# A change to a kernel

A Trainium2 kernel in raw Bass. Each change is traced through the code before it is run; then its result is given, and at the end why.

## The inputs

From the reference program:

~~~python
kernel_name = 'mk_seq_postln_d1_jaxref_r8_56b916'
_drawn_inputs = setup_inputs
def setup_inputs(seed: int=0):
    np.random.seed(seed)
    _w = jnp.asarray
    def _L0_attn_setup():
        import jax, jax.numpy as jnp
        import numpy as np
        D_MODEL = 256
        N_QUERY = 4
        N_HEAD = 8
        D_HEAD = D_MODEL // (N_QUERY * N_HEAD)
        D_KV = D_HEAD * N_HEAD
        BATCH, SEQ = (2, 256)
        key = jax.random.key(seed)
        ks = jax.random.split(key, 5)
        w_scale = 1.0 / np.sqrt(D_MODEL).astype(np.float32)
        x = jax.random.normal(ks[0], (BATCH, SEQ, D_MODEL), jnp.float32)
        Wq = jax.random.normal(ks[1], (D_MODEL, D_MODEL), jnp.float32) * w_scale
        Wk = jax.random.normal(ks[2], (D_KV, D_MODEL), jnp.float32) * w_scale
        Wv = jax.random.normal(ks[3], (D_KV, D_MODEL), jnp.float32) * w_scale
        memory = jax.random.normal(ks[4], (D_KV, D_KV), jnp.float32) * 0.02
        memory_norm = jnp.ones((D_KV, 1), jnp.float32)
        memory_weight = jnp.ones((1,), jnp.float32)
        return dict(x=x, Wq=Wq, Wk=Wk, Wv=Wv, memory=memory, memory_norm=memory_norm, memory_weight=memory_weight)
    _L0_attn_in = _L0_attn_setup()
    def _L0_ffn_setup():
        import jax, jax.numpy as jnp
        import numpy as np
        D_MODEL = 256
        D_EXPERT = 1024
        EPS = 1e-08
        def ternary_quant(w):
            scale = jnp.mean(jnp.abs(w)) + EPS
            q = jnp.clip(jnp.round(w / scale), -1.0, 1.0) * scale
            return w + jax.lax.stop_gradient(q - w)
        key = jax.random.key(seed)
        k_x, k_up, k_gate, k_down = jax.random.split(key, 4)
        std_in = 1.0 / np.sqrt(D_MODEL)
        std_exp = 1.0 / np.sqrt(D_EXPERT)
        return {'x': jax.random.normal(k_x, (4, 256, D_MODEL), dtype=jnp.float32), 'W_up': jax.random.normal(k_up, (D_EXPERT, D_MODEL), dtype=jnp.float32) * std_in, 'W_gate': jax.random.normal(k_gate, (D_EXPERT, D_MODEL), dtype=jnp.float32) * std_in, 'W_down': jax.random.normal(k_down, (D_MODEL, D_EXPERT), dtype=jnp.float32) * std_exp}
    _L0_ffn_in = _L0_ffn_setup()
    _d = {'L0_attn_x': _L0_attn_in['x'], 'L0_attn_Wq': _L0_attn_in['Wq'], 'L0_attn_Wk': _L0_attn_in['Wk'], 'L0_attn_Wv': _L0_attn_in['Wv'], 'L0_attn_memory': _L0_attn_in['memory'], 'L0_attn_memory_norm': _L0_attn_in['memory_norm'], 'L0_attn_memory_weight': _L0_attn_in['memory_weight'], 'L0_ffn_W_up': _L0_ffn_in['W_up'], 'L0_ffn_W_gate': _L0_ffn_in['W_gate'], 'L0_ffn_W_down': _L0_ffn_in['W_down']}
    _x0 = _d['L0_attn_x']
    _d['L0_attn_x'] = jax.random.normal(jax.random.fold_in(jax.random.key(seed), 1), (2, 1024, 256), dtype=_x0.dtype)
    del _x0
    return _d
def setup_inputs(seed=0):
    import zlib
    import numpy as np
    out = dict(_drawn_inputs(seed))
    spreads = {'L0_attn_memory_norm': (1.0, 0.2)}
    factors = {}
    for name, (base, spread) in spreads.items():
        noise = np.random.default_rng([zlib.crc32(name.encode()), seed]).standard_normal(out[name].shape)
        drawn = base * np.exp(spread * noise) if base else spread * noise
        out[name] = jnp.asarray(drawn.astype(out[name].dtype))
    for name, factor in factors.items():
        out[name] = (out[name] * factor).astype(out[name].dtype)
    return out
~~~

## The kernel

This version passes the check below. Parts that the changes do not touch are left out, as marked.

~~~python
from contextlib import ExitStack
import concourse.bass as bass
from concourse import mybir
F32 = mybir.dt.float32
BF16 = mybir.dt.bfloat16
FP16 = mybir.dt.float16
ALU = mybir.AluOpType
ACT = mybir.ActivationFunctionType
AX = mybir.AxisListType
P = 128
BATCH, SEQ, DM = 2, 1024, 256
NQ, NH, DH = 4, 8, 8
DKV = NH * DH
DE = 1024
SCALE = float(1.0 / (DH ** 0.5))
LN_EPS = 1e-5
Q_EPS = 1e-8
PIECES = 3
HALF = 512
CHUNKS = BATCH * SEQ // HALF
TPC = HALF // P
KC = DM // P
PROD_ROWS = PIECES * PIECES * DH
MAX_ROW = 96
ROWS = MAX_ROW + PIECES
TB = SEQ // P
HG = 4
ITERS = (SEQ // HALF) * NQ
QUADS = 4 * ITERS
TILES = TB * HG
PAIRS = HG * TPC
PSLOTS = 16
VW = 32
ER = DE // P
CONSTS = 9
FINE = 2.0 ** -11
def attention_ffn_kernel(nc, x, Wq, Wk, Wv, memory, memory_norm, memory_weight, W_up, W_gate, W_down, out):
    with ExitStack() as ctx:
        def sb(name, shape, dt=F32):
            return ctx.enter_context(nc.sbuf_tensor(name, shape, dt))
        def sem(name):
            return ctx.enter_context(nc.semaphore(name))
        xr = sb("xr", [P, BATCH * SEQ // P, DM])
# ... lines 44 to 49 left out
        identf = sb("identf", [P, P])
# ... lines 51 to 57 left out
        w1 = sb("w1", [P, 4])
        wraw = sb("wraw", [P, 3, DM])
        WT = sb("WT", [P, KC, 3 * P])
        memd = sb("memd", [P, 130])
        pcs = [sb(f"pcs{j}", [P, PIECES, HALF], BF16) for j in range(3)]
        rest = [sb(f"rest{j}", [P, HALF]) for j in range(3)]
        elu_e = [sb(f"elu_e{j}", [P, HALF]) for j in range(2)]
        sig = [sb(f"sig{j}", [P, HALF]) for j in range(2)]
        amem = sb("amem", [P, 2, DM])
        rmem = sb("rmem", [P, 2, 4])
        xT = prob[:, 0:4, :].rearrange("p (k c) s -> p k c s", k=KC)
        fraw = sb("fraw", [P, ER * DM])
        tern = sb("tern", [P, 3, ER * DM], BF16)
        tneg = sb("tneg", [P, ER * DM], BF16)
        wsum = sb("wsum", [P, 3])
# ... lines 73 to 86 left out
        coarse = sb("coarse", [P, 1])
        zc = fraw[:, 0:KC * HALF].rearrange("p (k s) -> p k s", k=KC)
        ps = ctx.enter_context(nc.psum_tensor("ps", [P, 8, HALF], F32))
        DOWN_BANKS = (4, 7)
        ACC, MISC_SLOT, SEL0 = 7, 12, 64
        MISC = 4 + MISC_SLOT % 3
        def slot_of(t):
            return t + (t >= MISC_SLOT)
        qd = nc.dram_tensor("q_pieces", (PIECES, BATCH, ITERS, DKV, HALF), BF16, kind="Internal").ap()
        kd = nc.dram_tensor("k_pieces", (PIECES, BATCH, DKV, SEQ), BF16, kind="Internal").ap()
        x_in = [sem(f"x_in{c}") for c in range(CHUNKS)]
        zero_rows = sem("zero_rows")
        memd_zero, w_in, mem_in, mw_in = sem("memd_zero"), sem("w_in"), sem("mem_in"), sem("mw_in")
        ident_ready, const_ready = sem("ident_ready"), sem("const_ready")
        wt_ready, wt_copied = sem("wt_ready"), sem("wt_copied")
        xt_ready, xt_copied = sem("xt_ready"), sem("xt_copied")
        proj_ready, hi_done, v_done = sem("proj_ready"), sem("hi_done"), sem("v_done")
        rest_done, mid_done, lo_done = sem("rest_done"), sem("mid_done"), sem("lo_done")
        neg_done, exp_done, em_done, sig_done = sem("neg_done"), sem("exp_done"), sem("em_done"), sem("sig_done")
        pc_out = [sem(f"pc_out{j}") for j in range(3)]
        mem_ready, mem_scaled, xr_done = sem("mem_ready"), sem("mem_scaled"), sem("xr_done")
        w_step, rm_step = sem("w_step"), sem("rm_step")
        kop_in = [sem(f"kop_in{b}") for b in range(BATCH)]
# ... lines 110 to 113 left out
        score_b, prob_done, pv_done = sem("score_b"), sem("prob_done"), sem("pv_done")
        acc_saved, sel_ready, rden_done, sel_used = sem("acc_saved"), sem("sel_ready"), sem("rden_done"), sem("sel_used")
        f_in, fsum_done, fsum_all, fscale_step = sem("f_in"), sem("fsum_done"), sem("fsum_all"), sem("fscale_step")
# ... lines 117 to 119 left out
        z_done, zt_ready, zhi_done, zrest_done, zp_done = sem("z_done"), sem("zt_ready"), sem("zhi_done"), sem("zrest_done"), sem("zp_done")
# ... lines 121 to 125 left out
        f_dram = [W_up.rearrange("(p r) d -> p (r d)", r=ER), W_gate.rearrange("(p r) d -> p (r d)", r=ER),
                  W_down.rearrange("(c p) e -> p c e", p=P)]
        def fraw_to(w):
            return fraw[:, :].rearrange("p (c e) -> p c e", c=KC) if w == 2 else fraw[:, :]
        def at(i, c, k):
            return i + (c + k) // 4, (c + k) % 4
        def is_last(i):
            return isinstance(i, int) and i == ITERS - 1
        def chunk(g):
            b, hs = g % 2, g // 2
            return b, hs, slice(TB * b + TPC * hs, TB * b + TPC * (hs + 1))
        def zbank(g, kc):
            return (2 if g == 0 else 5) + kc
        def is_first(i, c):
            return isinstance(i, int) and 4 * i + c == 0
        def exists(i, c, k):
            return not isinstance(i, int) or 4 * i + c + k < QUADS
        def all_quads(eng, quad):
# ... lines 144 to 152 left out
        def _(sp):
# ... lines 154 to 163 left out
            def load_qop(i, c):
                b, hg = c // 2, c % 2
                for a in range(PIECES):
                    src = qd[a, b, i, hg * HG * DH:(hg + 1) * HG * DH, :].rearrange("(h d) s -> d h s", d=DH)
                    for k in range(PIECES):
                        r = DH * (PIECES * a + k)
                        sp.dma_start(qop[r:r + DH, c, :, :], src).then_inc(qop_in[c], 16)
            for ch in range(CHUNKS):
                b, hs = ch // 2, ch % 2
                for j in range(3):
# ... lines 174 to 177 left out
                    else:
                        dst = kd[:, b, :, hs * HALF:(hs + 1) * HALF].rearrange("a f s -> f a s")
                        sp.dma_start(dst, pcs[2][0:DKV, :, :]).then_inc(pc_out[j], 16)
                if ch == 0:
                    sp.wait_ge(zero_rows, 2)
                    sp.wait_ge(pc_out[0], 16)
                    load_qop(0, 0)
                    load_qop(0, 1)
                if ch == 2:
                    sp.wait_ge(pc_out[0], 16 * 3)
                    load_qop(0, 2)
                if hs == 1:
                    sp.wait_ge(pc_out[2], 16 * (ch + 1))
                    for k in range(PIECES):
                        src = kd[k, b].rearrange("(h d) t -> d h t", d=DH)
                        for a in range(PIECES):
                            r = DH * (PIECES * a + k)
                            sp.dma_start(kop[r:r + DH, b, :, :], src).then_inc(kop_in[b], 16)
            for j in range(2):
                sp.wait_ge(pc_out[j], 16 * CHUNKS)
            def move_max(i, c):
                sp.wait_ge(mt_copied, 4 * i + c + 1)
                for a in range(PIECES):
                    sp.dma_start(qop[MAX_ROW + a:MAX_ROW + a + 1, c, :, :].rearrange("o h s -> o (h s)"),
                                 mrow[PAIRS * a:PAIRS * (a + 1), c % 2, :]).then_inc(mrow_in[c], 16)
            def quad(i, c):
                if exists(i, c, 3):
                    sp.wait_ge(score_b, TILES * (4 * i + c))
                    load_qop(*at(i, c, 3))
                if exists(i, c, 1):
                    move_max(*at(i, c, 1))
# ... lines 209 to 217 left out
        def _(pool):
# ... lines 219 to 236 left out
            def add_mem(ch):
                for st in range(TPC):
                    n = TPC * ch + st
                    pool.wait_ge(mem_scaled, n + 1)
                    pool.tensor_tensor(xr[:, n, :], xr[:, n, :], amem[:, n % 2, :], ALU.add).then_inc(xr_done, 1)
            for ch in range(CHUNKS):
                for j in range(3):
                    np_ = P if j < 2 else DKV
                    pool.wait_ge(mid_done, 3 * ch + j + 1)
                    pool.tensor_tensor(pcs[j][0:np_, 2, :], rest[j][0:np_, :], pcs[j][0:np_, 1, :], ALU.subtract).then_inc(lo_done, 1)
                for j in range(2):
                    pool.wait_ge(exp_done, 2 * ch + j + 1)
                    pool.tensor_scalar(elu_e[j][:, :], elu_e[j][:, :], -1.0, None, ALU.add).then_inc(em_done, 1)
                if ch:
                    add_mem(ch - 1)
            add_mem(CHUNKS - 1)
            def split_max(i, c):
                q = 4 * i + c
                if not (isinstance(i, int) and q < 2):
                    pool.wait_ge(mt_ready, q - 1)
                pool.wait_ge(max_done, PAIRS * (q + 1))
                m, pc = mx[:, c % 2, :], mpc[:, c % 2, :]
                pool.tensor_tensor(pc[:, 0:PAIRS], m, zeros[:, :], ALU.add).then_inc(split_step, 1)
                pool.wait_ge(split_step, 4 * q + 1)
                pool.tensor_tensor(mrest[:, :], m, pc[:, 0:PAIRS], ALU.subtract).then_inc(split_step, 1)
# ... lines 262 to 273 left out
            def quad(i, c):
                if exists(i, c, 1):
                    split_max(*at(i, c, 1))
                if isinstance(i, int) and i == 0 and c > 0:
                    if c == 1:
                        pool.wait_ge(fscale_step, 3)
                    ternary(c - 1)
# ... lines 281 to 300 left out
        def _(act):
            act.dma_start(fraw_to(0), f_dram[0]).then_inc(f_in, 16)
            for kc in range(KC):
                act.wait_ge(wt_ready, kc + 1)
                nc.scalar.activation(WT[:, kc, :], ps[:, kc, 0:3 * P], ACT.Copy).then_inc(wt_copied, 1)
            for ch in range(CHUNKS):
                b, hs = ch // 2, ch % 2
                for kc in range(KC):
                    act.wait_ge(xt_ready, KC * ch + kc + 1)
                    if ch >= 2:
                        act.wait_ge(proj_ready, 4 * (ch - 1))
                    nc.scalar.activation(xT[:, kc, ch % 2, :], ps[:, kc, :], ACT.Copy).then_inc(xt_copied, 1)
                for j in range(3):
                    np_ = P if j < 2 else DKV
                    act.wait_ge(proj_ready, 4 * ch + j + 1)
                    if ch:
                        act.wait_ge(pc_out[j], 16 * ch)
                    nc.scalar.activation(pcs[j][0:np_, 0, :], ps[0:np_, 2 + j, :], ACT.Copy).then_inc(hi_done, 1)
                for j in range(3):
                    np_ = P if j < 2 else DKV
                    act.wait_ge(rest_done, 3 * ch + j + 1)
                    nc.scalar.activation(pcs[j][0:np_, 1, :], rest[j][0:np_, :], ACT.Copy).then_inc(mid_done, 1)
                    if j < 2:
                        if ch:
                            act.wait_ge(sig_done, 2 * (ch - 1) + j + 1)
                        nc.scalar.activation(elu_e[j][:, :], ps[:, 2 + j, :], ACT.Relu, scale=-1.0).then_inc(neg_done, 1)
                act.wait_ge(proj_ready, 4 * ch + 4)
                act.wait_ge(const_ready, CONSTS)
                nc.scalar.activation(vop[:, b, hs * TPC:(hs + 1) * TPC, :, 0:DH],
                                     ps[:, 5, 0:TPC * DKV].rearrange("p (t h d) -> p t h d", t=TPC, h=NH),
                                     ACT.Copy).then_inc(v_done, 1)
                for j in range(2):
                    act.wait_ge(neg_done, 2 * ch + j + 1)
                    nc.scalar.activation(elu_e[j][:, :], elu_e[j][:, :], ACT.Exp, scale=-1.0).then_inc(exp_done, 1)
                if ch == 0:
                    act.wait_ge(mw_in, 16)
                    nc.scalar.activation(w1[:, 1:2], w1[:, 0:1], ACT.Exp, scale=-1.0).then_inc(w_step, 1)
            for w in range(3):
                act.wait_ge(f_in, 16 * (w + 1))
                nc.scalar.activation(tern[:, w, :], fraw[:, :], ACT.Abs, accum_out=wsum[:, w:w + 1]).then_inc(fsum_done, 1)
                act.wait_ge(fsum_done, w + 1)
                if w < 2:
                    act.dma_start(fraw_to(w + 1), f_dram[w + 1]).then_inc(f_in, 16)
            act.dma_start(fraw_to(0), f_dram[0]).then_inc(f_in2, 16)
            def high_pieces(g):
                for kc in range(KC):
                    act.wait_ge(zt_ready, KC * g + kc + 1)
                    if g >= 2:
                        act.wait_ge(gate_ready, ER * (g - 1))
                    nc.scalar.activation(zp[:, g % 2, 0, kc, :], ps[:, zbank(g, kc), :], ACT.Copy).then_inc(zhi_done, 1)
            def save_acc(i, c):
# ... lines 352 to 384 left out
        def _(dve):
# ... lines 386 to 388 left out
            def memory_weight_sigmoid():
                dve.wait_ge(w_step, 1)
                v.tensor_scalar(w1[:, 1:2], w1[:, 1:2], 1.0, None, ALU.add).then_inc(w_step, 1)
                dve.wait_ge(w_step, 2)
                v.reciprocal(w1[:, 2:3], w1[:, 1:2]).then_inc(w_step, 1)
                dve.wait_ge(w_step, 3)
                v.tensor_scalar(w1[:, 3:4], w1[:, 2:3], -1.0, 1.0, ALU.mult, ALU.add).then_inc(w_step, 1)
            def scale_mem(ch):
                for st in range(TPC):
                    n = TPC * ch + st
                    num = ps[:, 6 + n % 2, 0:260].rearrange("p (f c) -> p f c", f=2)
                    dve.wait_ge(mem_ready, n + 1)
                    rm = rmem[:, n % 2, :].rearrange("p (f m) -> p f m", f=2)
                    v.reciprocal(rm, num[:, :, P:P + 2]).then_inc(rm_step, 1)
                    dve.wait_ge(rm_step, 2 * n + 1)
                    v.tensor_scalar(rmem[:, n % 2, :], rmem[:, n % 2, :], w1[:, 2:3], None, ALU.mult).then_inc(rm_step, 1)
                    dve.wait_ge(rm_step, 2 * n + 2)
                    if n >= 2:
                        dve.wait_ge(xr_done, n - 1)
                    v.tensor_tensor(amem[:, n % 2, :].rearrange("p (f m k) -> p f m k", f=2, m=2),
                                    num[:, :, 0:P].rearrange("p f (m k) -> p f m k", m=2),
                                    rm.unsqueeze(3).broadcast_to([P, 2, 2, DKV]), ALU.mult).then_inc(mem_scaled, 1)
            for ch in range(CHUNKS):
                for j in range(3):
                    np_ = P if j < 2 else DKV
                    dve.wait_ge(hi_done, 3 * ch + j + 1)
                    if ch:
                        dve.wait_ge(lo_done, 3 * (ch - 1) + j + 1)
                    v.tensor_tensor(rest[j][0:np_, :], ps[0:np_, 2 + j, :], pcs[j][0:np_, 0, :], ALU.subtract).then_inc(rest_done, 1)
                if ch == 1:
                    memory_weight_sigmoid()
                if ch:
                    scale_mem(ch - 1)
                for j in range(2):
                    dve.wait_ge(em_done, 2 * ch + j + 1)
                    v.scalar_tensor_tensor(out=sig[j][:, :], in0=ps[:, 2 + j, :], scalar=0.0, in1=elu_e[j][:, :],
                                           op0=ALU.max, op1=ALU.add).then_inc(sig_done, 1)
            scale_mem(CHUNKS - 1)
            def take_max(i, c, pairs):
                q = 4 * i + c
                for p in pairs:
                    dve.wait_ge(score_a, PAIRS * q + p + 1)
                    if p == 0 and not (isinstance(i, int) and q < 2):
                        dve.wait_ge(split_step, 4 * (q - 1))
                    v.tensor_reduce(mx[:, c % 2, p:p + 1], ps[:, 2 * (p % 2):2 * (p % 2) + 2, :],
                                    AX.XY, ALU.max, negate=True).then_inc(max_done, 1)
            def copy_mt(i, c):
                q = 4 * i + c
                dve.wait_ge(mt_ready, q + 1)
                if not (isinstance(i, int) and q < 2):
                    if isinstance(i, int) and i == 0:
                        dve.wait_ge(mrow_in[(c - 2) % 4], 16 * PIECES)
                    elif c >= 2:
                        dve.wait_ge(mrow_in[c - 2], 16 * PIECES * (i + 1))
                    else:
                        dve.wait_ge(mrow_in[c + 2], 16 * PIECES * i)
                v.tensor_copy(mrow[:, c % 2, :], ps[0:PIECES * PAIRS, MISC, 0:P // 2].bitcast(BF16)).then_inc(mt_copied, 1)
            def normalize(i, c):
                q = 4 * i + c
                sel = ps[:, MISC, SEL0:SEL0 + TPC * HG * 9].rearrange("p (t h w) -> p t h w", t=TPC, h=HG)
                dve.wait_ge(sel_ready, q + 1)
                v.reciprocal(rden[:, :, :], sel[:, :, :, DH]).then_inc(rden_done, 1)
                dve.wait_ge(rden_done, q + 1)
                v.tensor_tensor(attn[:, i, c // 2, :, HG * DH * (c % 2):HG * DH * (c % 2 + 1)].rearrange("p t (h d) -> p t h d", h=HG),
                                sel[:, :, :, 0:DH], rden[:, :, :].unsqueeze(3).broadcast_to([P, TPC, HG, DH]),
                                ALU.mult).then_inc(sel_used, 1)
            def quad(i, c):
                has_max = exists(i, c, 2)
                if has_max:
                    take_max(*at(i, c, 2), range(0, 6))
                if exists(i, c, 1):
                    copy_mt(*at(i, c, 1))
                if not is_first(i, c):
                    normalize(*at(i, c, -1))
                if has_max:
                    take_max(*at(i, c, 2), range(6, PAIRS))
                if is_last(i) and c == 2:
                    copy_weights(0, 4)
                    norm_attention(0)
                    norm_attention(1)
                if is_last(i) and c == 3:
                    copy_weights(4, 2)
                    rest_pieces(0)
                    norm_attention(2)
# ... lines 473 to 522 left out
            def norm_out(g):
                b, _, tiles = chunk(g)
                dve.wait_ge(y2_done, 2 * (g + 1))
                if g >= 2:
                    dve.wait_ge(out_done[b], 16)
                layer_norm(CHUNKS + g, xr[:, tiles, :], yout[:, b, :, :], yout_done)
            take_max(0, 0, range(PAIRS))
            take_max(0, 1, range(0, 4))
            copy_mt(0, 0)
            take_max(0, 1, range(4, PAIRS))
            dve.wait_ge(fsum_all, 1)
            v.tensor_scalar(wscale[:, :, 0], ps[:, MISC, 0:3], 1.0 / (DE * DM), Q_EPS, ALU.mult, ALU.add).then_inc(fscale_step, 1)
            dve.wait_ge(fscale_step, 1)
            v.tensor_scalar(wscale[:, :, 1], wscale[:, :, 0], 0.5, None, ALU.mult).then_inc(fscale_step, 1)
            v.tensor_scalar(wscale[:, :, 2], wscale[:, :, 0], -0.5, None, ALU.mult).then_inc(fscale_step, 1)
            all_quads(dve, quad)
            make_hidden(0)
# ... lines 540 to 550 left out
        def _(pe):
            pe.wait_ge(ident_ready, 2)
            pe.wait_ge(w_in, 48)
            for kc in range(KC):
                for f in range(3):
                    last = pe.transpose(ps[:, kc, P * f:P * (f + 1)], wraw[:, f, P * kc:P * (kc + 1)], identf[:, :])
                last.then_inc(wt_ready, 1)
            def read_memory(ch):
                pe.wait_ge(mem_in, 64)
                pe.wait_ge(sig_done, 2 * ch + 2)
                for st in range(TPC):
                    n = TPC * ch + st
                    if n >= 2:
                        pe.wait_ge(mem_scaled, n - 1)
                    for f in range(2):
                        last = pe.matmul(ps[:, 6 + n % 2, 130 * f:130 * (f + 1)], sig[f][:, P * st:P * (st + 1)],
                                         memd[:, :], start=True, stop=True)
                    last.then_inc(mem_ready, 1)
            for ch in range(CHUNKS):
                pe.wait_ge(x_in[ch], 16)
                for kc in range(KC):
                    if ch == 0:
                        pe.wait_ge(wt_copied, kc + 1)
                    else:
                        pe.wait_ge(xt_copied, KC * (ch - 1) + kc + 1)
                    for st in range(TPC):
                        last = pe.transpose(ps[:, kc, P * st:P * (st + 1)], xr[:, TPC * ch + st, P * kc:P * (kc + 1)], identf[:, :])
                    last.then_inc(xt_ready, 1)
                pe.wait_ge(xt_copied, KC * (ch + 1))
                for j in range(3):
                    np_ = P if j < 2 else DKV
                    if ch and j < 2:
                        pe.wait_ge(sig_done, 2 * (ch - 1) + j + 1)
                    elif ch:
                        pe.wait_ge(rest_done, 3 * ch)
                    for kc in range(KC):
                        last = pe.matmul(ps[0:np_, 2 + j, :], WT[:, kc, P * j:P * j + np_], xT[:, kc, ch % 2, :],
                                         start=(kc == 0), stop=(kc == KC - 1))
                    last.then_inc(proj_ready, 1)
                if ch:
                    pe.wait_ge(v_done, ch)
                for st in range(TPC):
                    for kc in range(KC):
                        last = pe.matmul(ps[:, 5, DKV * st:DKV * (st + 1)], xT[:, kc, ch % 2, P * st:P * (st + 1)],
                                         WT[:, kc, 2 * P + DKV:3 * P], start=(kc == 0), stop=(kc == KC - 1))
                last.then_inc(proj_ready, 1)
                if ch:
                    read_memory(ch - 1)
            read_memory(CHUNKS - 1)
            def max_scores(i, c, pairs):
                q, b, hg = 4 * i + c, c // 2, c % 2
                for p in pairs:
                    j, st = p // TPC, p % TPC
                    if p == 0:
                        pe.wait_ge(qop_in[c], 16 * PIECES * PIECES * (i + 1))
                    if not (is_first(i, c) and p < 2):
                        pe.wait_ge(max_done, PAIRS * q + p - 1)
                    for half in range(2):
                        last = pe.matmul(ps[:, 2 * (p % 2) + half, :], qop[0:MAX_ROW, c, j, P * st:P * (st + 1)],
                                         kop[0:MAX_ROW, b, HG * hg + j, HALF * half:HALF * (half + 1)], start=True, stop=True)
                    last.then_inc(score_a, 1)
            def turn_max(i, c):
                q = 4 * i + c
                pe.wait_ge(split_step, 4 * (q + 1))
                pe.transpose(ps[:, MISC, 0:P // 2].bitcast(BF16), mpc[:, c % 2, :], identb[:, :]).then_inc(mt_ready, 1)
# ... lines 616 to 620 left out
            def scores(i, c, t):
                q, b, hg, tb, j = 4 * i + c, c // 2, c % 2, t // HG, t % HG
                if t == 0:
                    pe.wait_ge(mrow_in[c], 16 * PIECES * (i + 1))
                before = slot_of(t) - 3
                if before == MISC_SLOT:
                    misc_read(i, c)
                elif before >= 0 or not is_first(i, c):
                    pe.wait_ge(prob_done, TILES * q + before + 1 - (before > MISC_SLOT))
                pe.matmul(ps[:, 4 + slot_of(t) % 3, :], kop[0:ROWS, b, HG * hg + j, P * tb:P * (tb + 1)],
                          qop[0:ROWS, c, j, :], start=True, stop=True).then_inc(score_b, 1)
# ... lines 632 to 648 left out
            def quad(i, c):
                for tb in range(TB):
                    if HG * tb == MISC_SLOT:
                        pe.wait_ge(prob_done, TILES * (4 * i + c) + MISC_SLOT - 2)
                        if not is_first(i, c):
                            select(*at(i, c, -1))
                        if exists(i, c, 1):
                            turn_max(*at(i, c, 1))
                    scores(i, c, HG * tb)
                    if exists(i, c, 2):
                        max_scores(*at(i, c, 2), [2 * tb])
                    scores(i, c, HG * tb + 1)
                    scores(i, c, HG * tb + 2)
                    if exists(i, c, 2):
                        max_scores(*at(i, c, 2), [2 * tb + 1])
                    scores(i, c, HG * tb + 3)
                    if is_last(i) and c == 2 and tb in (1, 3):
                        turn_up_gate(tb // 2)
                    if is_last(i) and c == 3 and tb == 1:
                        turn_down()
                    if is_last(i) and c == 3 and tb == 2:
                        turn_rows(0)
                    if tb:
                        times_v(i, c, tb - 1)
                    elif not is_first(i, c):
                        times_v(*at(i, c, -1), TB - 1)
            def turn_up_gate(w):
                pe.wait_ge(tern_step, 9)
                pe.wait_ge(max_done, PAIRS * QUADS)
                for kc in range(KC):
                    for r in range(ER):
                        last = pe.transpose(ps[:, KC * w + kc, :].bitcast(BF16)[:, P * r:P * (r + 1)],
                                            tern[:, w, DM * r + P * kc:DM * r + P * (kc + 1)], identb[:, :])
                    last.then_inc(tt_ready, 1)
# ... lines 683 to 717 left out
            def down(g):
# ... lines 719 to 724 left out
                for st in range(TPC):
# ... lines 726 to 728 left out
                                         start=(r == 0), stop=(r == ER - 1))
                    if st % 2:
                        last.then_inc(down_ready, 1)
            pe.wait_ge(xt_copied, KC * CHUNKS)
            pe.wait_ge(sig_done, 2 * CHUNKS)
            pe.wait_ge(rest_done, 3 * CHUNKS)
            pe.wait_ge(v_done, CHUNKS)
            pe.wait_ge(mem_scaled, TPC * CHUNKS)
            pe.wait_ge(kop_in[0], 16 * PIECES * PIECES)
            pe.wait_ge(const_ready, CONSTS)
            max_scores(0, 0, range(PAIRS))
            max_scores(0, 1, range(0, 4))
            turn_max(0, 0)
            max_scores(0, 1, range(4, PAIRS))
            pe.wait_ge(fsum_done, 3)
            pe.wait_ge(mt_copied, 1)
            pe.matmul(ps[:, MISC, 0:3], ones[:, :], wsum[:, :], start=True, stop=True).then_inc(fsum_all, 1)
            pe.wait_ge(fscale_step, 1)
            pe.wait_ge(kop_in[1], 16 * PIECES * PIECES)
            all_quads(pe, quad)
            times_v(ITERS - 1, 3, TB - 1)
            pe.wait_ge(prob_done, TILES * QUADS)
            up_gate(0)
            select(ITERS - 1, 3)
# ... lines 753 to 758 left out
_INS = ["L0_attn_x", "L0_attn_Wq", "L0_attn_Wk", "L0_attn_Wv", "L0_attn_memory", "L0_attn_memory_norm",
        "L0_attn_memory_weight", "L0_ffn_W_up", "L0_ffn_W_gate", "L0_ffn_W_down"]
def kernel(**inputs):
# ... lines 762 to 767 left out
    for name in _INS:
        a = _np.ascontiguousarray(inputs[name])
        arrays[f"in_{name}"] = a
        args.append(nc.dram_tensor(f"in_{name}", a.shape, _mybir.dt.from_np(a.dtype), kind="ExternalInput").ap())
    args.append(nc.dram_tensor("out_0", (2, 1024, 256), _mybir.dt.float32, kind="ExternalOutput").ap())
# ... lines 773 to 776 left out
~~~

## The check

Each version is built for the chip and then run in the instruction-level simulator with its race detector on. The run must end, and the outputs must be finite and agree with the reference within bounds. A version can fail by a data race, a semaphore race, a deadlock, NaN or inf, wrong values, a read of memory that it has not written, or a refusal by the build. The simulator fills memory that was never written with NaN and refuses most reads of bytes that still belong to an earlier tile.

## Change 1, to the kernel above

~~~diff
--- before.py
+++ after.py
@@ -87,9 +87,15 @@
         coarse = sb("coarse", [P, 1])
         zc = fraw[:, 0:KC * HALF].rearrange("p (k s) -> p k s", k=KC)
         ps = ctx.enter_context(nc.psum_tensor("ps", [P, 8, HALF], F32))
-        DOWN_BANKS = (4, 7)
-        ACC, MISC_SLOT, SEL0 = 7, 12, 64
+        DOWN_BANKS = (6, 7)
+        ACC, MISC_SLOT, SEL0 = 7, 20, 64
         MISC = 4 + MISC_SLOT % 3
+        def x_bank(ch, kc):
+            return kc if ch < 2 else 4 + kc
+        def proj_bank(ch, j):
+            return ((2, 3, 4, 5), (6, 7, 4, 5), (6, 7, 5, 4), (6, 7, 5, 4))[ch][j]
+        def mem_bank(ch, st):
+            return st % 2 if ch < 2 else 4 + st % 2
         def slot_of(t):
             return t + (t >= MISC_SLOT)
         qd = nc.dram_tensor("q_pieces", (PIECES, BATCH, ITERS, DKV, HALF), BF16, kind="Internal").ap()
@@ -135,7 +141,7 @@
             b, hs = g % 2, g // 2
             return b, hs, slice(TB * b + TPC * hs, TB * b + TPC * (hs + 1))
         def zbank(g, kc):
-            return (2 if g == 0 else 5) + kc
+            return (2 if g == 0 else 4) + kc
         def is_first(i, c):
             return isinstance(i, int) and 4 * i + c == 0
         def exists(i, c, k):
@@ -182,7 +188,6 @@
                     sp.wait_ge(zero_rows, 2)
                     sp.wait_ge(pc_out[0], 16)
                     load_qop(0, 0)
-                    load_qop(0, 1)
                 if ch == 2:
                     sp.wait_ge(pc_out[0], 16 * 3)
                     load_qop(0, 2)
@@ -193,6 +198,8 @@
                         for a in range(PIECES):
                             r = DH * (PIECES * a + k)
                             sp.dma_start(kop[r:r + DH, b, :, :], src).then_inc(kop_in[b], 16)
+                if ch == 1:
+                    load_qop(0, 1)
             for j in range(2):
                 sp.wait_ge(pc_out[j], 16 * CHUNKS)
             def move_max(i, c):
@@ -202,7 +209,8 @@
                                  mrow[PAIRS * a:PAIRS * (a + 1), c % 2, :]).then_inc(mrow_in[c], 16)
             def quad(i, c):
                 if exists(i, c, 3):
-                    sp.wait_ge(score_b, TILES * (4 * i + c))
+                    if not is_first(i, c):
+                        sp.wait_ge(score_b, TILES * (4 * i + c))
                     load_qop(*at(i, c, 3))
                 if exists(i, c, 1):
                     move_max(*at(i, c, 1))
@@ -244,12 +252,11 @@
                     np_ = P if j < 2 else DKV
                     pool.wait_ge(mid_done, 3 * ch + j + 1)
                     pool.tensor_tensor(pcs[j][0:np_, 2, :], rest[j][0:np_, :], pcs[j][0:np_, 1, :], ALU.subtract).then_inc(lo_done, 1)
-                for j in range(2):
-                    pool.wait_ge(exp_done, 2 * ch + j + 1)
-                    pool.tensor_scalar(elu_e[j][:, :], elu_e[j][:, :], -1.0, None, ALU.add).then_inc(em_done, 1)
-                if ch:
-                    add_mem(ch - 1)
-            add_mem(CHUNKS - 1)
+                if ch == 1:
+                    add_mem(0)
+                    add_mem(1)
+                if ch > 1:
+                    add_mem(ch)
             def split_max(i, c):
                 q = 4 * i + c
                 if not (isinstance(i, int) and q < 2):
@@ -303,44 +310,52 @@
             for kc in range(KC):
                 act.wait_ge(wt_ready, kc + 1)
                 nc.scalar.activation(WT[:, kc, :], ps[:, kc, 0:3 * P], ACT.Copy).then_inc(wt_copied, 1)
-            for ch in range(CHUNKS):
-                b, hs = ch // 2, ch % 2
+            def copy_x(ch):
                 for kc in range(KC):
                     act.wait_ge(xt_ready, KC * ch + kc + 1)
                     if ch >= 2:
                         act.wait_ge(proj_ready, 4 * (ch - 1))
-                    nc.scalar.activation(xT[:, kc, ch % 2, :], ps[:, kc, :], ACT.Copy).then_inc(xt_copied, 1)
+                    nc.scalar.activation(xT[:, kc, ch % 2, :], ps[:, x_bank(ch, kc), :], ACT.Copy).then_inc(xt_copied, 1)
+            def sum_weight(w):
+                act.wait_ge(f_in, 16 * (w + 1))
+                nc.scalar.activation(tern[:, w, :], fraw[:, :], ACT.Abs, accum_out=wsum[:, w:w + 1]).then_inc(fsum_done, 1)
+                act.wait_ge(fsum_done, w + 1)
+                if w < 2:
+                    act.dma_start(fraw_to(w + 1), f_dram[w + 1]).then_inc(f_in, 16)
+            copy_x(0)
+            for ch in range(CHUNKS):
+                b, hs = ch // 2, ch % 2
                 for j in range(3):
                     np_ = P if j < 2 else DKV
                     act.wait_ge(proj_ready, 4 * ch + j + 1)
                     if ch:
                         act.wait_ge(pc_out[j], 16 * ch)
-                    nc.scalar.activation(pcs[j][0:np_, 0, :], ps[0:np_, 2 + j, :], ACT.Copy).then_inc(hi_done, 1)
+                    nc.scalar.activation(pcs[j][0:np_, 0, :], ps[0:np_, proj_bank(ch, j), :], ACT.Copy).then_inc(hi_done, 1)
+                if ch == 0:
+                    copy_x(1)
                 for j in range(3):
                     np_ = P if j < 2 else DKV
                     act.wait_ge(rest_done, 3 * ch + j + 1)
                     nc.scalar.activation(pcs[j][0:np_, 1, :], rest[j][0:np_, :], ACT.Copy).then_inc(mid_done, 1)
-                    if j < 2:
-                        if ch:
-                            act.wait_ge(sig_done, 2 * (ch - 1) + j + 1)
-                        nc.scalar.activation(elu_e[j][:, :], ps[:, 2 + j, :], ACT.Relu, scale=-1.0).then_inc(neg_done, 1)
                 act.wait_ge(proj_ready, 4 * ch + 4)
                 act.wait_ge(const_ready, CONSTS)
                 nc.scalar.activation(vop[:, b, hs * TPC:(hs + 1) * TPC, :, 0:DH],
-                                     ps[:, 5, 0:TPC * DKV].rearrange("p (t h d) -> p t h d", t=TPC, h=NH),
+                                     ps[:, proj_bank(ch, 3), 0:TPC * DKV].rearrange("p (t h d) -> p t h d", t=TPC, h=NH),
                                      ACT.Copy).then_inc(v_done, 1)
+                for j in range(2):
+                    if ch:
+                        act.wait_ge(sig_done, 2 * (ch - 1) + j + 1)
+                    nc.scalar.activation(elu_e[j][:, :], ps[:, proj_bank(ch, j), :], ACT.Relu, scale=-1.0).then_inc(neg_done, 1)
                 for j in range(2):
                     act.wait_ge(neg_done, 2 * ch + j + 1)
                     nc.scalar.activation(elu_e[j][:, :], elu_e[j][:, :], ACT.Exp, scale=-1.0).then_inc(exp_done, 1)
                 if ch == 0:
                     act.wait_ge(mw_in, 16)
                     nc.scalar.activation(w1[:, 1:2], w1[:, 0:1], ACT.Exp, scale=-1.0).then_inc(w_step, 1)
-            for w in range(3):
-                act.wait_ge(f_in, 16 * (w + 1))
-                nc.scalar.activation(tern[:, w, :], fraw[:, :], ACT.Abs, accum_out=wsum[:, w:w + 1]).then_inc(fsum_done, 1)
-                act.wait_ge(fsum_done, w + 1)
-                if w < 2:
-                    act.dma_start(fraw_to(w + 1), f_dram[w + 1]).then_inc(f_in, 16)
+                if ch:
+                    sum_weight(ch - 1)
+                if ch in (1, 2):
+                    copy_x(ch + 1)
             act.dma_start(fraw_to(0), f_dram[0]).then_inc(f_in2, 16)
             def high_pieces(g):
                 for kc in range(KC):
@@ -393,37 +408,34 @@
                 v.reciprocal(w1[:, 2:3], w1[:, 1:2]).then_inc(w_step, 1)
                 dve.wait_ge(w_step, 3)
                 v.tensor_scalar(w1[:, 3:4], w1[:, 2:3], -1.0, 1.0, ALU.mult, ALU.add).then_inc(w_step, 1)
-            def scale_mem(ch):
-                for st in range(TPC):
-                    n = TPC * ch + st
-                    num = ps[:, 6 + n % 2, 0:260].rearrange("p (f c) -> p f c", f=2)
-                    dve.wait_ge(mem_ready, n + 1)
-                    rm = rmem[:, n % 2, :].rearrange("p (f m) -> p f m", f=2)
-                    v.reciprocal(rm, num[:, :, P:P + 2]).then_inc(rm_step, 1)
-                    dve.wait_ge(rm_step, 2 * n + 1)
-                    v.tensor_scalar(rmem[:, n % 2, :], rmem[:, n % 2, :], w1[:, 2:3], None, ALU.mult).then_inc(rm_step, 1)
-                    dve.wait_ge(rm_step, 2 * n + 2)
-                    if n >= 2:
-                        dve.wait_ge(xr_done, n - 1)
-                    v.tensor_tensor(amem[:, n % 2, :].rearrange("p (f m k) -> p f m k", f=2, m=2),
-                                    num[:, :, 0:P].rearrange("p f (m k) -> p f m k", m=2),
-                                    rm.unsqueeze(3).broadcast_to([P, 2, 2, DKV]), ALU.mult).then_inc(mem_scaled, 1)
-            for ch in range(CHUNKS):
-                for j in range(3):
-                    np_ = P if j < 2 else DKV
-                    dve.wait_ge(hi_done, 3 * ch + j + 1)
-                    if ch:
-                        dve.wait_ge(lo_done, 3 * (ch - 1) + j + 1)
-                    v.tensor_tensor(rest[j][0:np_, :], ps[0:np_, 2 + j, :], pcs[j][0:np_, 0, :], ALU.subtract).then_inc(rest_done, 1)
-                if ch == 1:
-                    memory_weight_sigmoid()
+            def scale_mem(ch, st):
+                n = TPC * ch + st
+                num = ps[:, mem_bank(ch, st), 0:260].rearrange("p (f c) -> p f c", f=2)
+                dve.wait_ge(mem_ready, n + 1)
+                rm = rmem[:, n % 2, :].rearrange("p (f m) -> p f m", f=2)
+                v.reciprocal(rm, num[:, :, P:P + 2]).then_inc(rm_step, 1)
+                dve.wait_ge(rm_step, 2 * n + 1)
+                v.tensor_scalar(rmem[:, n % 2, :], rmem[:, n % 2, :], w1[:, 2:3], None, ALU.mult).then_inc(rm_step, 1)
+                dve.wait_ge(rm_step, 2 * n + 2)
+                if n >= 2:
+                    dve.wait_ge(xr_done, n - 1)
+                v.tensor_tensor(amem[:, n % 2, :].rearrange("p (f m k) -> p f m k", f=2, m=2),
+                                num[:, :, 0:P].rearrange("p f (m k) -> p f m k", m=2),
+                                rm.unsqueeze(3).broadcast_to([P, 2, 2, DKV]), ALU.mult).then_inc(mem_scaled, 1)
+            def take_rest(ch, j):
+                np_ = P if j < 2 else DKV
+                dve.wait_ge(hi_done, 3 * ch + j + 1)
                 if ch:
-                    scale_mem(ch - 1)
+                    dve.wait_ge(lo_done, 3 * (ch - 1) + j + 1)
+                v.tensor_tensor(rest[j][0:np_, :], ps[0:np_, proj_bank(ch, j), :], pcs[j][0:np_, 0, :], ALU.subtract).then_inc(rest_done, 1)
+            def elu(ch):
+                for j in range(2):
+                    dve.wait_ge(exp_done, 2 * ch + j + 1)
+                    v.tensor_scalar(elu_e[j][:, :], elu_e[j][:, :], -1.0, None, ALU.add).then_inc(em_done, 1)
                 for j in range(2):
                     dve.wait_ge(em_done, 2 * ch + j + 1)
-                    v.scalar_tensor_tensor(out=sig[j][:, :], in0=ps[:, 2 + j, :], scalar=0.0, in1=elu_e[j][:, :],
+                    v.scalar_tensor_tensor(out=sig[j][:, :], in0=ps[:, proj_bank(ch, j), :], scalar=0.0, in1=elu_e[j][:, :],
                                            op0=ALU.max, op1=ALU.add).then_inc(sig_done, 1)
-            scale_mem(CHUNKS - 1)
             def take_max(i, c, pairs):
                 q = 4 * i + c
                 for p in pairs:
@@ -453,15 +465,17 @@
                                 sel[:, :, :, 0:DH], rden[:, :, :].unsqueeze(3).broadcast_to([P, TPC, HG, DH]),
                                 ALU.mult).then_inc(sel_used, 1)
             def quad(i, c):
-                has_max = exists(i, c, 2)
-                if has_max:
-                    take_max(*at(i, c, 2), range(0, 6))
+                split = MISC_SLOT // 2 - HG * TPC // 2
+                if exists(i, c, 1):
+                    take_max(*at(i, c, 1), range(PAIRS // 2, PAIRS))
+                if exists(i, c, 2):
+                    take_max(*at(i, c, 2), range(0, split))
                 if exists(i, c, 1):
                     copy_mt(*at(i, c, 1))
                 if not is_first(i, c):
                     normalize(*at(i, c, -1))
-                if has_max:
-                    take_max(*at(i, c, 2), range(6, PAIRS))
+                if exists(i, c, 2):
+                    take_max(*at(i, c, 2), range(split, PAIRS // 2))
                 if is_last(i) and c == 2:
                     copy_weights(0, 4)
                     norm_attention(0)
@@ -526,10 +540,36 @@
                 if g >= 2:
                     dve.wait_ge(out_done[b], 16)
                 layer_norm(CHUNKS + g, xr[:, tiles, :], yout[:, b, :, :], yout_done)
-            take_max(0, 0, range(PAIRS))
-            take_max(0, 1, range(0, 4))
+            for j in range(3):
+                take_rest(0, j)
+            elu(0)
+            for j in range(3):
+                take_rest(1, j)
+            memory_weight_sigmoid()
+            for st in range(TPC):
+                scale_mem(0, st)
+            elu(1)
+            for st in range(TPC):
+                scale_mem(1, st)
+            for j in range(3):
+                take_rest(2, j)
+            take_max(0, 0, range(0, 5))
+            elu(2)
+            take_max(0, 0, range(5, 6))
+            for st in range(TPC):
+                take_max(0, 0, [6 + st])
+                scale_mem(2, st)
+            take_max(0, 0, range(10, 13))
+            for j in range(3):
+                take_max(0, 0, [13 + j])
+                take_rest(3, j)
+            take_max(0, 1, range(0, 3))
+            elu(3)
+            take_max(0, 1, [3])
+            for st in range(TPC):
+                take_max(0, 1, [4 + st])
+                scale_mem(3, st)
             copy_mt(0, 0)
-            take_max(0, 1, range(4, PAIRS))
             dve.wait_ge(fsum_all, 1)
             v.tensor_scalar(wscale[:, :, 0], ps[:, MISC, 0:3], 1.0 / (DE * DM), Q_EPS, ALU.mult, ALU.add).then_inc(fscale_step, 1)
             dve.wait_ge(fscale_step, 1)
@@ -555,54 +595,65 @@
                 for f in range(3):
                     last = pe.transpose(ps[:, kc, P * f:P * (f + 1)], wraw[:, f, P * kc:P * (kc + 1)], identf[:, :])
                 last.then_inc(wt_ready, 1)
-            def read_memory(ch):
-                pe.wait_ge(mem_in, 64)
-                pe.wait_ge(sig_done, 2 * ch + 2)
+            def read_memory(ch, st):
+                n = TPC * ch + st
+                if st == 0:
+                    pe.wait_ge(mem_in, 64)
+                    pe.wait_ge(sig_done, 2 * ch + 2)
+                if n == 2 * TPC:
+                    pe.wait_ge(rest_done, 3 * ch + 3)
+                    pe.wait_ge(v_done, ch + 1)
+                elif n == 3 * TPC:
+                    pe.wait_ge(rest_done, 3 * ch + 3)
+                    pe.wait_ge(v_done, ch + 1)
+                elif n >= 2:
+                    pe.wait_ge(mem_scaled, n - 1)
+                for f in range(2):
+                    last = pe.matmul(ps[:, mem_bank(ch, st), 130 * f:130 * (f + 1)], sig[f][:, P * st:P * (st + 1)],
+                                     memd[:, :], start=True, stop=True)
+                last.then_inc(mem_ready, 1)
+            def turn_x(ch, kc):
+                pe.wait_ge(x_in[ch], 16)
+                if ch == 0:
+                    pe.wait_ge(wt_copied, kc + 1)
+                elif ch == 1:
+                    pe.wait_ge(xt_copied, kc + 1)
+                elif ch == 2:
+                    pe.wait_ge(rest_done, 3 * ch)
+                    pe.wait_ge(v_done, ch)
+                else:
+                    pe.wait_ge(mem_scaled, TPC * ch)
                 for st in range(TPC):
-                    n = TPC * ch + st
-                    if n >= 2:
-                        pe.wait_ge(mem_scaled, n - 1)
-                    for f in range(2):
-                        last = pe.matmul(ps[:, 6 + n % 2, 130 * f:130 * (f + 1)], sig[f][:, P * st:P * (st + 1)],
-                                         memd[:, :], start=True, stop=True)
-                    last.then_inc(mem_ready, 1)
-            for ch in range(CHUNKS):
-                pe.wait_ge(x_in[ch], 16)
+                    last = pe.transpose(ps[:, x_bank(ch, kc), P * st:P * (st + 1)], xr[:, TPC * ch + st, P * kc:P * (kc + 1)], identf[:, :])
+                last.then_inc(xt_ready, 1)
+            def project(ch, j):
+                np_ = P if j < 2 else DKV
+                if j == 0:
+                    pe.wait_ge(xt_copied, KC * (ch + 1))
+                if j < 2 and ch >= 2:
+                    pe.wait_ge(sig_done, 2 * (ch - 1) + j + 1)
+                if j == 2 and ch == 1:
+                    pe.wait_ge(rest_done, 3)
                 for kc in range(KC):
-                    if ch == 0:
-                        pe.wait_ge(wt_copied, kc + 1)
-                    else:
-                        pe.wait_ge(xt_copied, KC * (ch - 1) + kc + 1)
-                    for st in range(TPC):
-                        last = pe.transpose(ps[:, kc, P * st:P * (st + 1)], xr[:, TPC * ch + st, P * kc:P * (kc + 1)], identf[:, :])
-                    last.then_inc(xt_ready, 1)
-                pe.wait_ge(xt_copied, KC * (ch + 1))
-                for j in range(3):
-                    np_ = P if j < 2 else DKV
-                    if ch and j < 2:
-                        pe.wait_ge(sig_done, 2 * (ch - 1) + j + 1)
-                    elif ch:
-                        pe.wait_ge(rest_done, 3 * ch)
-                    for kc in range(KC):
-                        last = pe.matmul(ps[0:np_, 2 + j, :], WT[:, kc, P * j:P * j + np_], xT[:, kc, ch % 2, :],
-                                         start=(kc == 0), stop=(kc == KC - 1))
-                    last.then_inc(proj_ready, 1)
-                if ch:
-                    pe.wait_ge(v_done, ch)
+                    last = pe.matmul(ps[0:np_, proj_bank(ch, j), :], WT[:, kc, P * j:P * j + np_], xT[:, kc, ch % 2, :],
+                                     start=(kc == 0), stop=(kc == KC - 1))
+                last.then_inc(proj_ready, 1)
+            def project_v(ch):
+                if ch == 1:
+                    pe.wait_ge(v_done, 1)
                 for st in range(TPC):
                     for kc in range(KC):
-                        last = pe.matmul(ps[:, 5, DKV * st:DKV * (st + 1)], xT[:, kc, ch % 2, P * st:P * (st + 1)],
+                        last = pe.matmul(ps[:, proj_bank(ch, 3), DKV * st:DKV * (st + 1)], xT[:, kc, ch % 2, P * st:P * (st + 1)],
                                          WT[:, kc, 2 * P + DKV:3 * P], start=(kc == 0), stop=(kc == KC - 1))
                 last.then_inc(proj_ready, 1)
-                if ch:
-                    read_memory(ch - 1)
-            read_memory(CHUNKS - 1)
             def max_scores(i, c, pairs):
                 q, b, hg = 4 * i + c, c // 2, c % 2
                 for p in pairs:
                     j, st = p // TPC, p % TPC
                     if p == 0:
                         pe.wait_ge(qop_in[c], 16 * PIECES * PIECES * (i + 1))
+                        if isinstance(i, int) and i == 0 and c % 2 == 0:
+                            pe.wait_ge(kop_in[b], 16 * PIECES * PIECES)
                     if not (is_first(i, c) and p < 2):
                         pe.wait_ge(max_done, PAIRS * q + p - 1)
                     for half in range(2):
@@ -654,16 +705,17 @@
                             select(*at(i, c, -1))
                         if exists(i, c, 1):
                             turn_max(*at(i, c, 1))
+                    ahead, first = (1, PAIRS // 2 + 2 * tb) if tb < TB // 2 else (2, 2 * tb - TB)
                     scores(i, c, HG * tb)
-                    if exists(i, c, 2):
-                        max_scores(*at(i, c, 2), [2 * tb])
+                    if exists(i, c, ahead):
+                        max_scores(*at(i, c, ahead), [first])
                     scores(i, c, HG * tb + 1)
                     scores(i, c, HG * tb + 2)
-                    if exists(i, c, 2):
-                        max_scores(*at(i, c, 2), [2 * tb + 1])
+                    if exists(i, c, ahead):
+                        max_scores(*at(i, c, ahead), [first + 1])
                     scores(i, c, HG * tb + 3)
-                    if is_last(i) and c == 2 and tb in (1, 3):
-                        turn_up_gate(tb // 2)
+                    if is_last(i) and c == 2 and tb in (4, 6):
+                        turn_up_gate(tb // 2 - 2)
                     if is_last(i) and c == 3 and tb == 1:
                         turn_down()
                     if is_last(i) and c == 3 and tb == 2:
@@ -729,22 +781,45 @@
                                          start=(r == 0), stop=(r == ER - 1))
                     if st % 2:
                         last.then_inc(down_ready, 1)
-            pe.wait_ge(xt_copied, KC * CHUNKS)
-            pe.wait_ge(sig_done, 2 * CHUNKS)
-            pe.wait_ge(rest_done, 3 * CHUNKS)
-            pe.wait_ge(v_done, CHUNKS)
+            for ch in range(2):
+                for kc in range(KC):
+                    turn_x(ch, kc)
+                for j in range(3):
+                    project(ch, j)
+                project_v(ch)
+            for st in range(TPC):
+                read_memory(0, st)
+            for kc in range(KC):
+                turn_x(2, kc)
+            for st in range(TPC):
+                read_memory(1, st)
+            for j in range(3):
+                project(2, j)
+            project_v(2)
+            pe.wait_ge(mem_scaled, 2 * TPC)
+            max_scores(0, 0, range(0, 6))
+            for st in range(TPC):
+                max_scores(0, 0, [6 + st])
+                read_memory(2, st)
+            for kc in range(KC):
+                max_scores(0, 0, [10 + kc])
+                turn_x(3, kc)
+            for j in range(3):
+                max_scores(0, 0, [12 + j])
+                project(3, j)
+            max_scores(0, 0, [15])
+            project_v(3)
+            max_scores(0, 1, range(0, 4))
+            for st in range(TPC):
+                max_scores(0, 1, [4 + st])
+                read_memory(3, st)
             pe.wait_ge(mem_scaled, TPC * CHUNKS)
-            pe.wait_ge(kop_in[0], 16 * PIECES * PIECES)
             pe.wait_ge(const_ready, CONSTS)
-            max_scores(0, 0, range(PAIRS))
-            max_scores(0, 1, range(0, 4))
             turn_max(0, 0)
-            max_scores(0, 1, range(4, PAIRS))
             pe.wait_ge(fsum_done, 3)
             pe.wait_ge(mt_copied, 1)
             pe.matmul(ps[:, MISC, 0:3], ones[:, :], wsum[:, :], start=True, stop=True).then_inc(fsum_all, 1)
             pe.wait_ge(fscale_step, 1)
-            pe.wait_ge(kop_in[1], 16 * PIECES * PIECES)
             all_quads(pe, quad)
             times_v(ITERS - 1, 3, TB - 1)
             pe.wait_ge(prob_done, TILES * QUADS)
~~~

### Trace

1. Hunks in order, without judgement.
 - Constants: `MISC_SLOT` 12→20, so `MISC` goes from bank 4 to bank 6. `DOWN_BANKS` becomes (6,7). New maps `x_bank`, `proj_bank`, `mem_bank`.
 - `zbank(g≥1)`: banks 5,6 become 4,5.
 - SP: `load_qop(0, 1)` moves after the chunk 1 kop loads, and the `score_b` wait is skipped in the first quad.
 - Pool: the `-1.0` add on `elu_e` leaves; `add_mem` becomes 0 and 1 in ch 1, 2 in ch 2, 3 in ch 3.
 - ACT: `copy_x` and `sum_weight` interleaved with chunks; Relu placed after the V copy.
 - DVE: `scale_mem`, `take_rest`, `elu` as pieces; a new `quad` order; a new prologue mixing `take_max`.
 - PE: `read_memory`, `turn_x`, `project`, `project_v` as pieces; `kop_in` waits move into `max_scores`; `ahead, first` in `quad`; `turn_up_gate` at tb 4, 6; a new prologue.

2. Slot rotation. `slot_of(t)` gives slots 0..32 with 20 skipped. 33 is divisible by 3, so the rotation carries on unbroken from quad to quad, and each quad starts at bank 4. Slot 20 is bank 4+2=6=`MISC`. `HG * tb == MISC_SLOT` holds at tb=5. The wait there is `prob_done` 32q+18, so tiles 0..17 are done, and slot 17 is the previous user of bank 6. For t=22, slot 23, `before`=20 goes to `misc_read`. For t=21, slot 22, before=19, count 32q+20 names t=19. For t=23, slot 24, before=21, count is 32q+21, which names t=20. For t=0, before=-3, 32q-2 names tile 29 of the last quad, slot 30, bank 4. All agree.

3. Chunks 0 and 1 on PE. `turn_x(0)` uses banks 0,1 after `wt_copied`. Projections use 2,3,4 and V uses 5. `turn_x(1)` waits `xt_copied` 1,2 for the same banks. `project(1,0)` waits `xt_copied` 4 and takes the untouched banks 6,7. `project(1,2)` reuses bank 4 after `rest_done` 3, and the subtraction itself waits `hi_done`, so both readers are past. `project_v(1)` reuses 5 after `v_done` 1. On ACT, `copy_x(1)` stands after the three hi copies of chunk 0 and before the mid copies; PE reaches `turn_x(1)` after the projections those hi copies need. No cycle.

4. Can `read_memory(0)` overwrite banks 0,1 too early? Chunk 1's x there was copied before `project(1,0)` passed. For n≥2 the wait is `mem_scaled` n-1, which covers n-2 in that bank; n=4 needs 3, the scaling of n=2. It closes.

5. `turn_x(2)` takes banks 4,5: `rest_done` 6 frees bank 4, `v_done` 2 frees 5. `copy_x(2)` waits `proj_ready` 4 before overwriting xT half 0, all chunk 0 projections. `project(2)` waits `sig_done` 3,4 for banks 6,7, and `xt_copied` 6 frees 4,5 for j=2 (bank 5) and V (bank 4).

6. `pe.wait_ge(mem_scaled, 2 * TPC)` is 8, so banks 0,1 are read out before `max_scores(0,0)`. Banks 2,3 last held chunk 0's projections; `sig_done` 2, already met, follows Relu and both DVE reads. `qop_in[0]` 144 and `kop_in[0]` 144 are waited on.
 The `const_ready` wait now comes after these matmuls. Are constant rows then unordered? ACT waits `const_ready` before its first `v_done`, and PE has met `v_done` 2; SP waits `zero_rows` before the loads. The order is carried.

7. Interleaved prologue, PE against DVE.
 - PE p0..p5 need at most `max_done` 4; DVE takes 0..4 first, after `take_rest(2)`. p6 needs 5, met. `read_memory(2,0)` needs `sig_done` 6, `rest_done` 9, `v_done` 3; `elu(2)` follows take 4 and needs only ACT.
 - p7 needs 6: take 5 follows `elu(2)`. DVE take 6 then `scale_mem(2,0)`, whose `mem_ready` 9 PE issues before p7. The pattern runs to p9.
 - p10 needs 9 (take 8), then `turn_x(3,0)` needs `mem_scaled` 12, which follows take 9. `project(3)` waits `xt_copied` 8; ACT copies after `sum_weight(1)`, whose DMA was issued in `sum_weight(0)`.
 - p13 needs 12 (take 11), p14 needs 13 (take 12). DVE take 13 then `take_rest(3,0)` needs `hi_done` 10, from `project(3,0)`, issued before p13. p15 needs 14, take 13. Quad 1 p0 needs 15, take 14.
 - Quad 1 p4 needs 19, take 2, which precedes `elu(3)`. `read_memory(3,0)` needs `sig_done` 8, `rest_done` 12, `v_done` 4. p5 needs 20, take 3, after `elu(3)`. p7 needs 22, take 5. No cycle.

8. Pool against this. ch 1 blocks on `mem_scaled` 8 before the chunk 2 lo pieces; DVE needs `lo_done` 4..6 for `take_rest(2)`, already issued. `scale_mem(0)` n=2 needs `xr_done` 1, after chunk 1's lo pieces, which need `mid_done` 6 from `rest_done` 6; DVE does `take_rest(1)` first. `take_rest(3)` needs `lo_done` 7..9, before `add_mem(2)`. `scale_mem(3,0)` needs `xr_done` 11, within `add_mem(2)`. No cycle.
 `xr` itself: `add_mem(3)` starts after `mem_scaled` 13, beyond `turn_x(3)`.

9. Reuse of `sig` and `elu_e`. `elu(1)` follows `scale_mem(0,3)`, which waited `mem_ready` 4; `elu(2)` follows `mem_ready` 8; `elu(3)` follows 12. Relu waits the previous `sig_done`. The moved subtraction writes `elu_e` on DVE after `exp_done`, and `dve.wait_ge(em_done, …)` keeps the same-engine read after it; the Trainium skill says the DVE drain alone would not. Both operands are in SBUF.

10. Shared-bank reads by ACT and DVE, which the Trainium skill lists as collisions. Relu follows the mid copies, hence `rest_done` of j 0..2; the sig op follows `exp_done`, so after Relu. Chunk 2 V in bank 4 and rest j=2 in bank 5 differ. Banks 4,5 for chunk 2 memory wait for both. Closed.

11. SP. `load_qop(0, 1)` reads chunk 0 pieces, `pc_out[0]` 16 long met; its consumer comes after quad 0. Skipping `score_b` ≥ 0 drops nothing. `kop_in[1]` is now waited on in `max_scores(0,2)` p=0, before any b=1 read on PE. SP loads it before its quads.

12. Steady quad. PE: tb 0..3 give next quad's pairs 8..15, tb 4 gives pairs 0,1 two ahead, tb 5 does `select` and `turn_max`, tb 5..7 pairs 2..7. DVE: `split` = 10-8 = 2, so takes 8..15, 0,1, `copy_mt`, `normalize`, 2..7. The sequence matches. `turn_max` needs `split_step` after `max_done` 16(q+2), which takes 8..15 complete. `mx` reuse two quads on waits `split_step` 4(q+1), quad q's split. Quad 0 starts with (0,1) pairs 0..7 done in the prologue, so 8..15 continue `max_done` at 24.

13. Prologue end. Bank 6 for `turn_max(0,0)`: `sig_done` 8 met. The wsum matmul waits `mt_copied` 1 and `fsum_done` 3; the first scores wait `fscale_step` 1 for bank 6 and `mem_scaled` 16 for 4,5. Bank 7 for `ACC` was freed by `sig_done` 8.

14. Last quads. In (7,2) the final takes come from tb 0..3, so `turn_up_gate` at tb 4 waits `max_done` 512 that DVE reaches before `copy_mt`. The second comes at tb 6, after `normalize` can run; then `copy_weights(0, 4)`. In (7,3) `normalize` moves later but `turn_down` and `turn_rows(0)` were already ahead of it.

15. The tail permutes banks 4,5,6: MISC 4→6, z 5,6→4,5, down 4→6. Bodies of `select`, `misc_read`, `turn_rows`, `down`, `add_down`, `up_gate` are left out; the printed names move together, and `prob_done` of all quads precedes the tail.

16. Weighing: no unordered access or wait cycle was found. The riskiest new access is `read_memory(2,0)` writing bank 4 between score pairs, closed by `pe.wait_ge(v_done, ch + 1)` with `rest_done` 9 for its neighbour. Residual risk lies in the unprinted tail. The forecast is a pass.

Verdict before the run: it passes the check (chance of passing: 86 in 100).

### Result

The version passed the check.

## Why change 1 passed

A near version failed with a data race:

~~~text
PsumBankConflict: PSUM bank conflict (core 0): DVE READ(ps) and the earlier PE WRITE(ps) both use PSUM bank 6, partitions 0-31, and nothing orders them: the earlier instruction is PE instruction #3487 and engine DVE is only synchronized with PE instructions through #3479.
Prior Instruction I-6740 :  PE Matmult out=[dt.float32@ps_set+3456:[[4096, 128], [1, 128]]] in=[dt.float32@identf_set:[[128, 128], [1, 128]], dt.float32@xr_set+2944:[[4096, 128], [1, 128]]] start_tensor_calc=True stop_tensor_calc=True is_transpose=True tile_size=(128, 128) tile_position=(0, 0)  update:S[zt_ready]++1
[cut]
~~~

From that version to this one:

~~~diff
--- before.py
+++ after.py
@@ -88,5 +88,5 @@
         zc = fraw[:, 0:KC * HALF].rearrange("p (k s) -> p k s", k=KC)
         ps = ctx.enter_context(nc.psum_tensor("ps", [P, 8, HALF], F32))
-        DOWN_BANKS = (4, 7)
+        DOWN_BANKS = (6, 7)
         ACC, MISC_SLOT, SEL0 = 7, 20, 64
         MISC = 4 + MISC_SLOT % 3
@@ -142,5 +142,5 @@
             return b, hs, slice(TB * b + TPC * hs, TB * b + TPC * (hs + 1))
         def zbank(g, kc):
-            return (2 if g == 0 else 5) + kc
+            return (2 if g == 0 else 4) + kc
         def is_first(i, c):
             return isinstance(i, int) and 4 * i + c == 0
~~~

The easiest place to break is the tail. `MISC_SLOT` 12→20 moves `MISC` from `4 + 12 % 3` = bank 4 to `4 + 20 % 3` = bank 6. Code that uses `MISC` after the score quads, such as the last `select(ITERS - 1, 3)` read by `normalize` through `ps[:, MISC, ...]`, now lives in bank 6.

The line that keeps this right is `return (2 if g == 0 else 4) + kc`: for g≥1 the transposes of z go to banks 4 and 5. With the old 5, kc=1 lands in bank 6. `DOWN_BANKS = (6, 7)` moves with it, since 4 is now a z bank.

The near version shows what this prevents. It had `MISC_SLOT` 20 but kept `zbank` 5 and `DOWN_BANKS` (4, 7). Its message names a PE transpose with `update:S[zt_ready]++1` at element 3456 of `ps`; 3456 = 6·512 + 384, so bank 6, the st=3 part of a kc=1 transpose. A DVE read of bank 6 was synchronized with PE only through #3479, before #3487. The DVE instruction is cut; it is likely a `normalize` read of `MISC`.

The rule is in the message and in the Trainium skill's PSUM page: two engines on one bank and quadrant need an order, whatever the columns.

The trace in hindsight. The forecast was right. No single step decided it: steps 2 to 14 close the prologue and the steady quads, while step 15 passes the deciding place on "the printed names move together", a judgement resting on left-out bodies (`select`, `misc_read`, `turn_rows`, `down`, `add_down`, `up_gate`). It lists the right moves but never says that the old `zbank` would put kc=1 in `MISC`.

Step 16 names `read_memory(2,0)` as the riskiest access; its waits do close it, but the near run broke in the tail that step 16 leaves as residual. Step 14 also rests on unseen `copy_weights` and `turn_rows`.

Recounted, the counts hold. One clause of step 11 is loose: the consumer of `load_qop(0, 1)`, `max_scores(0, 1, ...)`, comes after the (0, 0) max scores but in the prologue, before `quad(0, 0)`; its wait on `qop_in[c]` orders it either way. The pass settles the tail doubt for the simulator only; the chip was not run.

To carry over. When a change moves a PSUM bank constant such as `MISC`, recompute every other bank map that was chosen around it, here `zbank` and `DOWN_BANKS`, for each index, and check that no two engines meet in one bank without a wait.
